# A change to a kernel

A Trainium2 kernel in raw Bass. Each change is traced through the code before it is run; then its result is given, and at the end why.

## The inputs

From the reference program:

~~~python
kernel_name = 'mk_adj_preln_d2_adj_r2_9c2e24'
_drawn_inputs = setup_inputs
def setup_inputs(seed: int=0):
    np.random.seed(seed)
    _w = jnp.asarray
    def _rec_inputs():
        import jax
        import jax.numpy as jnp
        _gk = jax.random.key(seed)
        x = -0.0005207 + 1.001 * jax.random.normal(jax.random.fold_in(_gk, 1), (4096, 128), jnp.float32)
        _w = (1.0 + jnp.arange(4096, dtype=jnp.float32)) ** (-0.5)
        _w = _w / _w.mean()
        _pij = jnp.clip(0.00390625 * _w[:, None] * _w[None, :], 0.0, 1.0)
        _a = jax.random.uniform(jax.random.fold_in(_gk, 2), (4096, 4096)) < _pij
        _a = jnp.logical_or(_a, jnp.eye(4096, dtype=bool))
        _af = _a.astype(jnp.float32)
        _af = _af * jax.random.uniform(jax.random.fold_in(_gk, 3), (4096, 4096), jnp.float32, 0.05, 1)
        adj = _af
        return (x, adj)
    x, adj = _rec_inputs()
    def _L0_gnn_setup():
        import jax, jax.numpy as jnp
        import numpy as np
        N = 4096
        D_IN = 128
        D_OUT = 128
        key = jax.random.key(seed)
        k1, k2, k3 = jax.random.split(key, 3)
        input = jax.random.normal(k1, (N, D_IN), dtype=jnp.float32)
        adjacencyMatrix = jax.random.uniform(k2, (N, N), dtype=jnp.float32)
        W = jax.random.normal(k3, (D_OUT, D_IN), dtype=jnp.float32) * (1.0 / np.sqrt(D_IN))
        return {'input': input, 'adjacencyMatrix': adjacencyMatrix, 'W': W}
    _L0_gnn_all = _L0_gnn_setup()
    _L0_gnn_in = {k: v for k, v in _L0_gnn_all.items() if k in ('W',)}
    del _L0_gnn_all
    def _L1_gnn_setup():
        import jax, jax.numpy as jnp
        import numpy as np
        N = 10000
        D = 128
        F = 128
        K = F // 8
        key = jax.random.key(seed)
        k1, k2, k3, k4, k5 = jax.random.split(key, 5)
        h = jax.random.normal(k1, (N, D), dtype=jnp.float32)
        adj = jax.random.uniform(k2, (N, N), dtype=jnp.float32)
        W1 = jax.random.normal(k3, (D, K), dtype=jnp.float32) * 0.05
        W2 = jax.random.normal(k4, (K, D, F), dtype=jnp.float32) * 0.05
        b = jax.random.normal(k5, (K, F), dtype=jnp.float32) * 0.05
        return {'h': h, 'adj': adj, 'W1': W1, 'W2': W2, 'b': b}
    _L1_gnn_all = _L1_gnn_setup()
    _L1_gnn_in = {k: v for k, v in _L1_gnn_all.items() if k in ('W1', 'W2', 'b')}
    del _L1_gnn_all
    return {'x': x, 'adj': adj, 'L0_gnn_W': _L0_gnn_in['W'], 'L1_gnn_W1': _L1_gnn_in['W1'], 'L1_gnn_W2': _L1_gnn_in['W2'], 'L1_gnn_b': _L1_gnn_in['b']}
def setup_inputs(seed=0):
    import zlib
    import numpy as np
    out = dict(_drawn_inputs(seed))
    spreads = {}
    factors = {}
    for name, (base, spread) in spreads.items():
        noise = np.random.default_rng([zlib.crc32(name.encode()), seed]).standard_normal(out[name].shape)
        drawn = base * np.exp(spread * noise) if base else spread * noise
        out[name] = jnp.asarray(drawn.astype(out[name].dtype))
    for name, factor in factors.items():
        out[name] = (out[name] * factor).astype(out[name].dtype)
    return out
~~~

## The kernel

This version passes the check below. Lines that stand in the diff are not repeated here, as marked.

~~~python
from contextlib import ExitStack
import concourse.bass as bass
from concourse import mybir
P = 128
# ... lines 5 to 10 stand in the diff
    def inc(self, instruction):
        instruction.then_inc(self.sem, 1)
        self.n += 1
    def wait(self, eng):
        eng.wait_ge(self.sem, self.base + self.n)
def two_graph_layers(nc, x_in, adj, adj_t, w_t, w1, w2, b, out):
    N, F = x_in.shape
    K = w1.shape[1]
    T = N // P
    CH = 512
    NC = N // CH
    G = CH // P
    R = 4
    KQ = CH // F
    Q = K // KQ
    UJ = 4
    NU = T // UJ
# ... lines 28 to 51 stand in the diff
        eps = sb("eps", [P, 1])
        zero = sb("zero", [P, 1])
        stats = sb("stats", [P, T, 6])
        tmp = sb("tmp", [P, 5, T])
        ln = sb("ln", [P, T, 2])
# ... lines 57 to 81 stand in the diff
        s_strip_read = sem("strip_read_by_vector")
        s_tail = sem("tail_product_ready")
        s_tail_added = sem("tail_added")
        s_rowps = sem("rowsum_in_psum")
        s_rows = sem("rowsum_ready")
        s_root = sem("root_ready")
        s_coef = sem("coefficients_ready")
        s_feat = sem("features_ready")
        s_step = sem("step_multiplied")
        s_v = sem("vector_steps")
        s_var = sem("variance_ready")
        s_std = sem("std_ready")
        s_evac = sem("propagated_out_of_psum_by_scalar")
        s_evacv = sem("propagated_out_of_psum_by_vector")
        s_pg = sem("propagated_group_copied")
        s_y = sem("y_ready")
        s_x1 = sem("x1_ready")
        s_passed = sem("scalar_wait_passed")
        s_var2 = sem("variance2_ready")
        s_std2 = sem("std2_ready")
        s_ln2 = sem("ln2_ready")
        s_h2 = sem("h2_ready")
        s_tr = sem("h2_transposed")
        s_h2t = sem("h2t_copied")
        s_nodeps = sem("node_in_psum")
# ... lines 107 to 114 stand in the diff
        s_res = sem("chunk_result_ready")
        s_out = sem("result_stored")
        block = ctx.enter_context(nc.Block())
        adj_u = adj_t.rearrange("(u j p) i -> u p j i", j=UJ, p=P)
        def tile(buf, t):
            return buf[:, t * P:(t + 1) * P]
        def at(buf, start, size):
            return buf[:, bass.ds(start, size)]
        @block.sync
        def _(sp):
            def load_rows(k):
                if k >= 2:
                    sp.wait_ge(s_natsum, k - 1)
                sp.dma_start(nat[k % 2][:, 0:N - k * P], adj[k * P:(k + 1) * P, k * P:N]).then_inc(s_nat[k % 2], 16)
            load_rows(0)
            sp.dma_start(xs[:, :].rearrange("p (t f) -> p t f", f=F),
                         x_in.rearrange("(t p) f -> p t f", p=P)).then_inc(s_x, 16)
            for k in range(T):
                if k >= R:
                    sp.wait_ge(s_step, k - R + 1)
                    sp.wait_ge(s_strip_read, k - R + 1)
# ... lines 136 to 171 stand in the diff
                nc.scalar.activation(nat[k % 2][:, 0:n], nat[k % 2][:, 0:n], ACT.Copy,
                                     accum_out=natsum[:, k:k + 1]).then_inc(s_natsum, 1)
            act.wait_ge(s_var, 1)
            nc.scalar.activation(tmp[:, 0, :], tmp[:, 4, :], ACT.Sqrt, bias=zero[:, 0:1]).then_inc(s_std, 1)
            sum_rows(0)
            for k in range(T):
                act.wait_ge(s_rows, k + 1)
                nc.scalar.activation(root[:, k:k + 1], rows[:, k:k + 1], ACT.Sqrt,
                                     bias=zero[:, 0:1]).then_inc(s_root, 1)
                act.wait_ge(s_coef, k + 1)
                if k >= 2:
                    act.wait_ge(s_step, k - 1)
                nc.scalar.activation(feat[:, k % 2, :], tile(xs, k), ACT.Relu, scale=coef[:, k % 2, 0:1],
# ... lines 185 to 190 stand in the diff
            act.wait_ge(s_evac, 4)
            act.wait_ge(s_evacv, 3)
            act.wait_ge(s_tail_added, T)
# ... lines 194 to 231 stand in the diff
            def then(instruction, step):
                step.inc(instruction)
                step.wait(dve)
            def variance(st, n, step):
                total, gap, sq, var = tmp[:, 1, 0:n], tmp[:, 2, 0:n], tmp[:, 3, 0:n], tmp[:, 4, 0:n]
                step.inc(nc.vector.tensor_tensor(total, st[:, 0:n, 1], st[:, 0:n, 4], ALU.add))
                step.inc(nc.vector.tensor_tensor(gap, st[:, 0:n, 1], st[:, 0:n, 4], ALU.subtract))
                then(nc.vector.tensor_tensor(sq, st[:, 0:n, 2], st[:, 0:n, 5], ALU.add), step)
                then(nc.vector.tensor_scalar(sq, sq, 1.0 / F, EPS, ALU.mult, ALU.add), step)
                then(nc.vector.tensor_tensor(gap, gap, gap, ALU.mult), step)
                return nc.vector.scalar_tensor_tensor(out=var, in0=gap, scalar=0.25, in1=sq, op0=ALU.mult, op1=ALU.add)
            def inverse_root(square, rt, dst, s, step):
                then(nc.vector.reciprocal(dst, rt), step)
                then(nc.vector.tensor_tensor(s, dst, dst, ALU.mult), step)
                then(nc.vector.tensor_tensor(s, s, square, ALU.mult), step)
                then(nc.vector.tensor_scalar(s, s, -0.5, 1.5, ALU.mult, ALU.add), step)
                then(nc.vector.tensor_tensor(dst, dst, s, ALU.mult), step)
            def ln_scales(n, dst, step):
                rstd = tmp[:, 0, 0:n]
                inverse_root(tmp[:, 4, 0:n], tmp[:, 0, 0:n], tmp[:, 2, 0:n], tmp[:, 3, 0:n], step)
                rstd = tmp[:, 2, 0:n]
                step.inc(nc.vector.tensor_copy(dst[:, 0:n, 0], rstd))
                return nc.vector.scalar_tensor_tensor(out=dst[:, 0:n, 1], in0=tmp[:, 1, 0:n], scalar=-0.5, in1=rstd,
                                                      op0=ALU.mult, op1=ALU.mult)
            dve.wait_ge(s_x, 16)
            for t in range(T):
                v.inc(nc.vector.bn_stats(stats[:, t, :], tile(xs, t)))
            v.wait(dve)
            variance(stats, T, v).then_inc(s_var, 1)
            dve.wait_ge(s_std, 1)
            then(ln_scales(T, ln, v), v)
            def degree(k):
                dve.wait_ge(s_natsum, k + 1)
                if k == 0:
                    nc.vector.tensor_copy(rows[:, 0:1], natsum[:, 0:1]).then_inc(s_rows, 1)
                else:
                    dve.wait_ge(s_rowps, k)
                    nc.vector.tensor_tensor(rows[:, k:k + 1], psrow, natsum[:, k:k + 1], ALU.add).then_inc(s_rows, 1)
                dve.wait_ge(s_root, k + 1)
                inverse_root(rows[:, k:k + 1], root[:, k:k + 1], deg[:, k:k + 1], dnew[:, 0:1], v)
                if k >= 2:
                    dve.wait_ge(s_feat, k - 1)
                nc.vector.tensor_scalar(coef[:, k % 2, :], ln[:, k, :], deg[:, k:k + 1], None,
                                        ALU.mult).then_inc(s_coef, 1)
            degree(0)
            tail_sum = prop_t[:, N - CH:N]
            for k in range(T):
                strip = ring[k % R]
                dve.wait_ge(s_ring[k % R], 16 * (k // R + 1))
                if k + 1 < T:
                    if k == 0:
                        ins = nc.vector.tensor_copy(part_blk[:, 1, :], tile(strip, 1))
                    else:
                        v.wait(dve)
                        if k >= 2:
                            dve.wait_ge(s_rowps, k - 1)
                        ins = nc.vector.tensor_tensor(part_blk[:, (k + 1) % 2, :], tile(part, k + 1),
                                                      tile(strip, k + 1), ALU.add)
                    ins.then_inc(s_part, 1)
                if k + 2 < T:
                    rest = slice((k + 2) * P, N)
                    if k == 0:
                        v.inc(nc.vector.tensor_copy(part[:, rest], strip[:, rest]))
                    else:
                        v.inc(nc.vector.tensor_tensor(part[:, rest], part[:, rest], strip[:, rest], ALU.add))
                dve.wait_ge(s_tail, k + 1)
                if k == 0:
                    nc.vector.tensor_copy(tail_sum, tail[:, :]).then_inc(s_tail_added, 1)
                else:
                    dve.wait_ge(s_tail_added, k)
                    nc.vector.tensor_tensor(tail_sum, tail_sum, tail[:, :], ALU.add).then_inc(s_tail_added, 1)
                v.wait(dve)
                dve.wait_ge(s_part, min(k + 1, T - 1))
# ... lines 305 to 310 stand in the diff
            def prep_x1(g, step):
                dve.wait_ge(s_y, g + 1)
                for t in range(G):
                    xt = at(xs, g * CH + t * P, P)
                    step.inc(nc.vector.scalar_tensor_tensor(out=xt, in0=tile(ps_y, t), scalar=at(deg, g * G + t, 1),
                                                            in1=xt, op0=ALU.mult, op1=ALU.add))
                step.wait(dve)
                dve.sem_inc(s_x1, 1)
                for t in range(G):
# ... lines 320 to 366 stand in the diff
                assert step.n == per, (step.n, per)
# ... lines 368 to 383 stand in the diff
                pe.wait_ge(s_feat, k + 1)
                nc.tensor.matmul(tail[:, :], f, strip[:, N - CH:N], start=True, stop=True).then_inc(s_tail, 1)
                for c in range(NC - 1):
                    if c == 3 and not last:
                        pe.wait_ge(s_part, k + 1)
                        pe.wait_ge(s_tail_added, k + 1)
                        nc.tensor.matmul(psrow, part_blk[:, (j + 1) % 2, :], ones[:, 0:1], start=True,
                                         stop=True).then_inc(s_rowps, 1)
                    ins = nc.tensor.matmul(ps[c][:, :], f, strip[:, c * CH:(c + 1) * CH], start=first, stop=last)
                ins.then_inc(s_step, 1)
            for k in range(R):
                pe.wait_ge(s_ring[k], 16)
                step1(k, k, first=(k == 0))
            with pe.Fori(1, T // R - 1) as it:
                for j in range(R):
                    pe.wait_ge(s_ring[j], it * 16 + 16)
                    step1(it * R + j, j)
            for j in range(R):
                pe.wait_ge(s_ring[j], 16 * (T // R))
                step1(T - R + j, j, last=(j == R - 1))
            pe.wait_ge(s_w, 64)
            def y_product(g, first=False):
                if not first:
                    pe.wait_ge(s_x1, g)
                pe.wait_ge(s_pg, g + 1)
                for t in range(G):
                    ins = nc.tensor.matmul(tile(ps_y, t), tile(prop_g, t), w_ts[:, :], start=True, stop=True)
                ins.then_inc(s_y, 1)
            def transposes(g):
                pe.wait_ge(s_h2, (g + 1) * G)
# ... lines 414 to 445 stand in the diff
            group(0, 0, first=True)
            group(1, 1)
            with pe.Fori(1, NC // 2 - 1) as it:
                group(it * 2, 0)
# ... lines 450 to 456 stand in the diff
                    pe.wait_ge(s_res, c - 1)
                pe.wait_ge(s_relu, c + 1)
# ... lines 459 to 481 stand in the diff
    import numpy as np
    import concourse.bacc as bacc
    from concourse.bass_utils import run_bass_kernel_spmd
    adj = np.asarray(adj)
    arrays = {
        "x": np.ascontiguousarray(x),
        "adj": np.ascontiguousarray(adj),
        "adj_t": np.ascontiguousarray(adj.T),
        "w_t": np.ascontiguousarray(np.asarray(L0_gnn_W).T),
        "w1": np.ascontiguousarray(L1_gnn_W1),
        "w2": np.ascontiguousarray(L1_gnn_W2),
        "b": np.ascontiguousarray(L1_gnn_b),
    }
    nc = bacc.Bacc("TRN2", target_bir_lowering=False, num_devices=1)
    args = [nc.dram_tensor(n, a.shape, mybir.dt.from_np(a.dtype), kind="ExternalInput").ap() for n, a in arrays.items()]
    out = nc.dram_tensor("out", arrays["x"].shape, F32, kind="ExternalOutput").ap()
    two_graph_layers(nc, *args, out)
    result = run_bass_kernel_spmd(nc, [arrays], core_ids=[0])
    return result.results[0]["out"]
~~~

## The check

Each version is built for the chip and then run in the instruction-level simulator with its race detector on. The run must end, and the outputs must be finite and agree with the reference within bounds. A version can fail by a data race, a semaphore race, a deadlock, NaN or inf, wrong values, a read of memory that it has not written, or a refusal by the build. The simulator fills memory that was never written with NaN and refuses most reads of bytes that still belong to an earlier tile.

## Change 1, to the kernel above

~~~diff
--- before.py
+++ after.py
@@ -5,6 +5,7 @@
 ALU = mybir.AluOpType
 ACT = mybir.ActivationFunctionType
 F32 = mybir.dt.float32
+F32R = mybir.dt.float32r
 class Steps:
     def __init__(self, sem, base=0):
         self.sem, self.base, self.n = sem, base, 0
@@ -28,24 +29,20 @@
     EPS = 1e-5
     assert F == P and NC == 8 and NU == 8 and T % R == 0
     with ExitStack() as ctx:
-        def sb(name, shape):
-            return ctx.enter_context(nc.sbuf_tensor(name, shape, F32))
+        def sb(name, shape, dtype=F32):
+            return ctx.enter_context(nc.sbuf_tensor(name, shape, dtype))
         def sem(name):
             return ctx.enter_context(nc.semaphore(name))
-        big = sb("big", [P, 2 * NU * UJ * CH])
-        ring = [big[:, s * N:(s + 1) * N] for s in range(R)]
-        nat = [big[:, (R + s) * N:(R + s + 1) * N] for s in range(2)]
-        unit = [big[:, s * UJ * CH:(s + 1) * UJ * CH].rearrange("p (j i) -> p j i", j=UJ) for s in range(2 * NU)]
+        def alloc(stack, name, shape, dtype=F32):
+            return stack.enter_context(nc.sbuf_tensor(name, shape, dtype))
         xs = sb("xs", [P, N])
-        part = sb("part", [P, N])
-        mixed = part
         prop_t = sb("prop_t", [P, N])
         node_t = prop_t[0:K, :]
+        w2_raw = prop_t[:, 0:K * F]
         part_blk = sb("part_blk", [P, 2, P])
         feat = sb("feat", [P, 2, F])
-        w2s = sb("w2s", [P, K * F])
         w_ts = sb("w_ts", [P, F])
-        w1s = sb("w1s", [P, K])
+        w1_raw = sb("w1_raw", [P, K])
         bs = sb("bs", [K, F])
         ident = sb("ident", [P, P])
         ones = sb("ones", [P, 2])
@@ -57,25 +54,46 @@
         natsum = sb("natsum", [P, T])
         rows = sb("rows", [P, T])
         root = sb("root", [P, T])
-        inv = sb("inv", [P, T])
         dnew = sb("dnew", [P, 2])
         deg = sb("deg", [P, T])
         coef = sb("coef", [P, 2, 2])
-        prop_g = sb("prop_g", [P, CH])
         ln2 = sb("ln2", [P, G, 2])
-        h2 = sb("h2", [P, CH])
-        h2t = sb("h2t", [P, 2, CH])
         node = sb("node", [P, 2, G * K])
-        mix = sb("mix", [P, 2, F])
         act2 = sb("act2", [P, 2, CH])
+        with ExitStack() as early:
+            w2_hi = alloc(early, "w2_hi", [P, K * F], F32R)
+            w2_lo = alloc(early, "w2_lo", [P, K * F], F32R)
+            w1_hi = alloc(early, "w1_hi", [P, P], F32R)
+            w1_lo = alloc(early, "w1_lo", [P, P], F32R)
+            prop_g = alloc(early, "prop_g", [P, CH])
+            h2 = alloc(early, "h2", [P, CH])
+            h2_hi = alloc(early, "h2_hi", [P, 2, CH], F32R)
+            h2_lo = alloc(early, "h2_lo", [P, 2, CH], F32R)
+            prods = alloc(early, "prods", [P, 2, 2 * KQ * F])
+            accs = alloc(early, "accs", [P, 2, 2, F])
+            sums = alloc(early, "sums", [P, 2, F])
+        adj_hi = sb("adj_hi", [P, 2, UJ * CH], F32R)
+        adj_lo = sb("adj_lo", [P, 2, UJ * CH], F32R)
+        sb("until_the_end_of_stage_2_buffers", [P, 1024 + 512 + 256])
+        with ExitStack() as early:
+            pieces = alloc(early, "pieces", [P, (R + 2) * N])
+            part = alloc(early, "part", [P, N])
+        ring = [pieces[:, s * N:(s + 1) * N] for s in range(R)]
+        nat = [pieces[:, (R + s) * N:(R + s + 1) * N] for s in range(2)]
+        units = sb("units", [P, NU * UJ * CH])
+        unit = [units[:, s * UJ * CH:(s + 1) * UJ * CH] for s in range(NU)]
+        mixed_hi = sb("mixed_hi", [P, N], F32R)
+        mixed_lo = sb("mixed_lo", [P, N], F32R)
         ps = [ctx.enter_context(nc.psum_tensor(f"ps{i}", [P, CH], F32)) for i in range(8)]
         tail, psrow = ps[7], ps[7][:, 0:1]
         ps_y, ps_t, ps_node, ps_node_t = ps[4], ps[5], ps[6], ps[7]
+        def scalar_banks(t):
+            return [0] if t % 2 == 0 else [0, 1]
         s_x = sem("x_landed")
         s_w = sem("weights_landed")
         s_nat = [sem(f"nat_landed{i}") for i in range(2)]
         s_ring = [sem(f"strip_landed{i}") for i in range(R)]
-        s_unit = [sem(f"unit_landed{i}") for i in range(2 * NU)]
+        s_unit = [sem(f"unit_landed{i}") for i in range(NU)]
         s_const = sem("constants_set")
         s_natsum = sem("natural_part_summed")
         s_part = sem("part_block_ready")
@@ -107,8 +125,19 @@
         s_node = sem("node_copied")
         s_node_t = sem("node_t_copied")
         s_prod = sem("mix_products_ready")
-        s_prod_read = sem("mix_products_read")
+        s_bank = [sem(f"mix_bank_read{q}") for q in range(Q)]
+        s_prods = sem("scalar_products_ready")
+        s_accs = sem("vector_sums_ready")
+        s_pool = sem("pool_steps")
+        s_sum = sem("tile_mixed")
+        s_mix_hi = sem("mixed_hi_ready")
         s_mixed = sem("mixed_ready")
+        s_w_split = sem("weights_hi_ready")
+        s_w_lo = sem("weights_lo_ready")
+        s_h2t_lo = sem("h2t_lo_ready")
+        s_hi = sem("unit_hi_ready")
+        s_lo = sem("unit_lo_ready")
+        s_pass = sem("pool_wait_passed")
         s_um = sem("unit_multiplied")
         s_relu = sem("chunk_activated")
         s_back = sem("chunk_transposed_back")
@@ -136,36 +165,59 @@
                 sp.dma_start(ring[k % R], adj_t[k * P:(k + 1) * P, :]).then_inc(s_ring[k % R], 16)
                 if k + 1 < T:
                     load_rows(k + 1)
-            def load_unit(c, u, slot):
-                sp.dma_start(unit[slot], adj_u[u][:, :, bass.ds(c * CH, CH)]).then_inc(s_unit[slot], 16)
-            sp.wait_ge(s_natsum, T)
+            def load_unit(c, u):
+                sp.dma_start(unit[u].rearrange("p (j i) -> p j i", j=UJ),
+                             adj_u[u][:, :, bass.ds(c * CH, CH)]).then_inc(s_unit[u], 16)
+            sp.wait_ge(s_step, T)
+            sp.wait_ge(s_strip_read, T)
             for u in range(NU):
-                load_unit(1, u, NU + u)
-            sp.wait_ge(s_step, T)
-            for u in range(NU):
-                load_unit(0, u, u)
-            with sp.Fori(1, NC // 2) as it:
-                for h in range(2):
-                    for u in range(NU):
-                        sp.wait_ge(s_um, it * (2 * NU) + (h * NU + u + 1 - 2 * NU))
-                        load_unit(it * 2 + h, u, h * NU + u)
+                load_unit(0, u)
+            with sp.Fori(1, NC) as c:
+                for u in range(NU):
+                    sp.wait_ge(s_lo, c * NU + (u + 1 - NU))
+                    load_unit(c, u)
             sp.wait_ge(s_out, 16 * NC)
         @block.gpsimd
         def _(pool):
             nc.gpsimd.memset(eps[:, :], EPS).then_inc(s_const, 1)
             nc.gpsimd.memset(zero[:, :], 0.0).then_inc(s_const, 1)
+            nc.gpsimd.memset(w1_hi[:, K:P].bitcast(F32), 0.0).then_inc(s_const, 1)
+            nc.gpsimd.memset(w1_lo[:, K:P].bitcast(F32), 0.0).then_inc(s_const, 1)
             nc.gpsimd.memset(ones[:, :], 1.0).then_inc(s_const, 1)
             nc.gpsimd.memset(ident[:, :], 0.0).then_inc(s_const, 1)
-            pool.wait_ge(s_const, 4)
+            pool.wait_ge(s_const, 6)
             nc.gpsimd.affine_select(out=ident[:, :], in_=ident[:, :], compare_op=ALU.not_equal, fill=1.0, base=0,
                                     pattern=[[-1, P]], channel_multiplier=1).then_inc(s_const, 1)
+            def merge(g, t, step):
+                idx = g * G + t
+                p, a = prods[:, t % 2, :], accs[:, t % 2, :, :]
+                pool.wait_ge(s_accs, idx + 1)
+                step.inc(nc.gpsimd.tensor_tensor(a[:, 0, :], a[:, 0, :], a[:, 1, :], ALU.add))
+                pool.wait_ge(s_prods, idx + 1)
+                n = len(scalar_banks(t)) * KQ
+                while n > 1:
+                    n //= 2
+                    step.inc(nc.gpsimd.tensor_tensor(p[:, 0:n * F], p[:, 0:n * F], p[:, n * F:2 * n * F], ALU.add))
+                    step.wait(pool)
+                nc.gpsimd.tensor_tensor(sums[:, t % 2, :], a[:, 0, :], p[:, 0:F], ALU.add).then_inc(s_sum, 1)
+                pool.wait_ge(s_mix_hi, idx + 1)
+                pool.sem_inc(s_pass, 1)
+                dst = bass.ds(g * CH + t * P, P)
+                nc.gpsimd.tensor_tensor(mixed_lo[:, dst], sums[:, t % 2, :], mixed_hi[:, dst].bitcast(F32),
+                                        ALU.subtract).then_inc(s_mixed, 1)
+            with pool.Fori(0, NC) as g:
+                per = sum(1 + (len(scalar_banks(t)) * KQ).bit_length() - 1 for t in range(G))
+                step = Steps(s_pool, g * per)
+                for t in range(G):
+                    merge(g, t, step)
+                assert step.n == per
         @block.scalar
         def _(act):
             act.dma_start(w_ts[:, :], w_t).then_inc(s_w, 16)
-            act.dma_start(w1s[:, :], w1).then_inc(s_w, 16)
+            act.dma_start(w1_raw[:, :], w1).then_inc(s_w, 16)
             act.dma_start(bs[:, :], b).then_inc(s_w, 16)
-            act.dma_start(w2s[:, :].rearrange("c (k f) -> c k f", f=F), w2.rearrange("k c f -> c k f")).then_inc(s_w, 16)
-            act.wait_ge(s_const, 5)
+            act.dma_start(w2_raw.rearrange("c (k f) -> c k f", f=F), w2.rearrange("k c f -> c k f")).then_inc(s_w, 16)
+            act.wait_ge(s_const, 7)
             def sum_rows(k):
                 n = N - k * P
                 act.wait_ge(s_nat[k % 2], 16 * (k // 2 + 1))
@@ -185,6 +237,11 @@
                                      bias=coef[:, k % 2, 1:2]).then_inc(s_feat, 1)
                 if k + 1 < T:
                     sum_rows(k + 1)
+                if k == T // 2:
+                    act.wait_ge(s_w, 64)
+                    nc.scalar.activation(w2_hi[:, :], w2_raw, ACT.Copy).then_inc(s_w_split, 1)
+                    nc.scalar.activation(w1_hi[:, 0:K], w1_raw[:, :], ACT.Copy).then_inc(s_w_split, 1)
+            act.wait_ge(s_w_lo, 2)
             act.wait_ge(s_step, T)
             for c in range(0, NC - 1, 2):
                 nc.scalar.activation(prop_t[:, c * CH:(c + 1) * CH], ps[c][:, :], ACT.Copy).then_inc(s_evac, 1)
@@ -194,38 +251,105 @@
             def pass_wait(semaphore, value):
                 act.wait_ge(semaphore, value)
                 act.sem_inc(s_passed, 1)
-            def prep(g, par, first):
+            def copy_group(g, first=False):
                 if not first:
                     pass_wait(s_y, g)
                 nc.scalar.activation(prop_g[:, :], at(prop_t, g * CH, CH), ACT.Copy).then_inc(s_pg, 1)
+            def std(g):
                 act.wait_ge(s_var2, g + 1)
                 nc.scalar.activation(tmp[:, 0, 0:G], tmp[:, 4, 0:G], ACT.Sqrt, bias=zero[:, 0:1]).then_inc(s_std2, 1)
+            def normed(g, first=False):
                 if not first:
                     act.wait_ge(s_tr, g)
                 pass_wait(s_ln2, g + 1)
                 for t in range(G):
                     nc.scalar.activation(tile(h2, t), at(xs, g * CH + t * P, P), ACT.Relu, scale=ln2[:, t, 0:1],
                                          bias=ln2[:, t, 1:2]).then_inc(s_h2, 1)
+            def high_part(g, par, slot_used=True):
                 act.wait_ge(s_tr, g + 1)
-                if not first:
+                if slot_used:
                     act.wait_ge(s_prod, (g - 1) * (Q * G))
-                nc.scalar.activation(h2t[:, par, :], ps_t[:, :], ACT.Copy).then_inc(s_h2t, 1)
+                nc.scalar.activation(h2_hi[:, par, :], ps_t[:, :], ACT.Copy).then_inc(s_h2t, 1)
+            def copy_node_t(g):
                 pass_wait(s_nodeps, g + 1)
                 nc.scalar.activation(node_t[:, bass.ds(g * CH, CH)], ps_node_t[0:K, :], ACT.Copy).then_inc(s_node_t, 1)
-            prep(0, 0, True)
-            prep(1, 1, False)
-            with act.Fori(1, NC // 2) as it:
-                prep(it * 2, 0, False)
-                prep(it * 2 + 1, 1, False)
-            def finish(c, h):
+            def products(g, par, t, first=False):
+                if not first:
+                    act.wait_ge(s_sum, g * G + (t - 1))
+                act.wait_ge(s_node, g + 1)
+                for q in scalar_banks(t):
+                    act.wait_ge(s_prod, g * (Q * G) + (t * Q + q + 1))
+                    for kk in range(KQ):
+                        k = q * KQ + kk
+                        ins = nc.scalar.activation(prods[:, t % 2, k * F:(k + 1) * F], ps[q][:, kk * F:(kk + 1) * F],
+                                                   ACT.Copy, scale=node[:, par, t * K + k:t * K + k + 1])
+                    ins.then_inc(s_bank[q], 1)
+                act.wait_ge(s_bank[q], q_uses(g, t))
+                act.sem_inc(s_prods, 1)
+            def mix_high(g, t):
+                pass_wait(s_sum, g * G + (t + 1))
+                nc.scalar.activation(mixed_hi[:, bass.ds(g * CH + t * P, P)], sums[:, t % 2, :],
+                                     ACT.Copy).then_inc(s_mix_hi, 1)
+            def q_uses(g, t):
+                return g * G + (t + 1)
+            def group(g, par, first=False, last=False, slot_used=True):
+                if not last:
+                    copy_group(g + 1)
+                products(g, par, 0, first)
+                if not first:
+                    mix_high(g - 1, G - 1)
+                products(g, par, 1, first)
+                mix_high(g, 0)
+                if not last:
+                    std(g + 1)
+                products(g, par, 2)
+                mix_high(g, 1)
+                if not last:
+                    normed(g + 1)
+                    high_part(g + 1, 1 - par, slot_used)
+                products(g, par, 3)
+                mix_high(g, 2)
+                if not last:
+                    copy_node_t(g + 1)
+            copy_group(0, first=True)
+            std(0)
+            normed(0, first=True)
+            high_part(0, 0, slot_used=False)
+            copy_node_t(0)
+            group(0, 0, first=True, slot_used=False)
+            group(1, 1)
+            with act.Fori(1, NC // 2 - 1) as it:
+                group(it * 2, 0)
+                group(it * 2 + 1, 1)
+            group(NC - 2, 0)
+            group(NC - 1, 1, last=True)
+            mix_high(NC - 1, G - 1)
+            act.wait_ge(s_prod, Q * T)
+            act.wait_ge(s_mixed, T)
+            def activate(c, h):
                 act.wait_ge(s_um, c * NU + NU)
                 nc.scalar.activation(act2[:, h, :], ps[h][:, :], ACT.Relu).then_inc(s_relu, 1)
+            def store(c):
                 act.wait_ge(s_res, c + 1)
                 act.dma_start(out.rearrange("(t p) f -> p t f", p=P)[:, bass.ds(c * G, G), :],
                               at(xs, c * CH, CH).rearrange("p (t f) -> p t f", f=F)).then_inc(s_out, 16)
-            with act.Fori(0, NC // 2) as it:
-                finish(it * 2, 0)
-                finish(it * 2 + 1, 1)
+            def chunk(c, h, first=False):
+                for u in range(NU):
+                    if not (first and u < 2):
+                        act.wait_ge(s_um, c * NU + (u - 1))
+                    act.wait_ge(s_unit[u], c * 16 + 16)
+                    nc.scalar.activation(adj_hi[:, u % 2, :], unit[u], ACT.Copy).then_inc(s_hi, 1)
+                    if u == 1 and not first:
+                        activate(c - 1, 1 - h)
+                    if u == 5 and not first:
+                        store(c - 1)
+            chunk(0, 0, first=True)
+            chunk(1, 1)
+            with act.Fori(1, NC // 2) as it:
+                chunk(it * 2, 0)
+                chunk(it * 2 + 1, 1)
+            activate(NC - 1, 1)
+            store(NC - 1)
         @block.vector
         def _(dve):
             v = Steps(s_v)
@@ -305,6 +429,12 @@
                 dve.sem_inc(s_strip_read, 1)
                 if k + 1 < T:
                     degree(k + 1)
+                if k == T // 2 + 1:
+                    dve.wait_ge(s_w_split, 2)
+                    nc.vector.tensor_tensor(w2_lo[:, :], w2_raw, w2_hi[:, :].bitcast(F32),
+                                            ALU.subtract).then_inc(s_w_lo, 1)
+                    nc.vector.tensor_tensor(w1_lo[:, 0:K], w1_raw[:, :], w1_hi[:, 0:K].bitcast(F32),
+                                            ALU.subtract).then_inc(s_w_lo, 1)
             dve.wait_ge(s_step, T)
             for c in range(1, NC - 1, 2):
                 nc.vector.tensor_copy(prop_t[:, c * CH:(c + 1) * CH], ps[c][:, :]).then_inc(s_evacv, 1)
@@ -320,47 +450,66 @@
                     step.inc(nc.vector.bn_stats(stats[:, t, :], at(xs, g * CH + t * P, P)))
                 step.wait(dve)
                 variance(stats, G, step).then_inc(s_var2, 1)
+            def prep_ln(g, step):
                 dve.wait_ge(s_std2, g + 1)
                 then(ln_scales(G, ln2, step), step)
                 dve.sem_inc(s_ln2, 1)
             def prep_node(g, par):
+                dve.wait_ge(s_h2t, g + 1)
+                nc.vector.tensor_tensor(h2_lo[:, par, :], ps_t[:, :], h2_hi[:, par, :].bitcast(F32),
+                                        ALU.subtract).then_inc(s_h2t_lo, 1)
+            def copy_node(g, par):
                 dve.wait_ge(s_nodeps, g + 1)
                 nc.vector.tensor_copy(node[:, par, :], ps_node[:, 0:G * K]).then_inc(s_node, 1)
-            def combine(g, par, t, step):
+            def combine(g, par, t, step, first=False):
+                idx = g * G + t
+                if not first:
+                    dve.wait_ge(s_sum, idx - 1)
+                n = 0
                 for q in range(Q):
+                    if q in scalar_banks(t):
+                        continue
                     dve.wait_ge(s_prod, g * (Q * G) + (t * Q + q + 1))
-                    if q == 0:
-                        dve.wait_ge(s_node, g + 1)
                     for kk in range(KQ):
                         k = q * KQ + kk
                         src = ps[q][:, kk * F:(kk + 1) * F]
                         nd = node[:, par, t * K + k:t * K + k + 1]
-                        o = mix[:, t % 2, :]
-                        if k == 0:
-                            then(nc.vector.tensor_scalar(o, src, nd, None, ALU.mult), step)
-                            continue
-                        dst = at(mixed, g * CH + t * P, P) if k == K - 1 else o
-                        ins = nc.vector.scalar_tensor_tensor(out=dst, in0=src, scalar=nd, in1=o, op0=ALU.mult,
-                                                             op1=ALU.add)
-                        if kk < KQ - 1:
-                            then(ins, step)
+                        acc = accs[:, t % 2, n % 2, :]
+                        if n < 2:
+                            step.inc(nc.vector.tensor_scalar(acc, src, nd, None, ALU.mult))
                         else:
-                            ins.then_inc(s_prod_read, 1)
-                            dve.wait_ge(s_prod_read, g * (Q * G) + (t * Q + q + 1))
-            def group(g, par, step, last=False):
-                combine(g, par, 0, step)
+                            dve.wait_ge(step.sem, step.base + (step.n - 1))
+                            step.inc(nc.vector.scalar_tensor_tensor(out=acc, in0=src, scalar=nd, in1=acc,
+                                                                    op0=ALU.mult, op1=ALU.add))
+                        n += 1
+                    if q < Q - 1:
+                        dve.wait_ge(step.sem, step.base + step.n)
+                        dve.sem_inc(s_bank[q], 1)
+                step.wait(dve)
+                dve.sem_inc(s_bank[Q - 1], 1)
+                dve.sem_inc(s_accs, 1)
+            def group(g, par, step, first=False, last=False):
+                combine(g, par, 0, step, first)
                 if not last:
                     prep_x1(g + 1, step)
-                combine(g, par, 1, step)
+                combine(g, par, 1, step, first)
+                if not last:
+                    prep_ln(g + 1, step)
                 combine(g, par, 2, step)
                 if not last:
                     prep_node(g + 1, 1 - par)
                 combine(g, par, 3, step)
+                if not last:
+                    copy_node(g + 1, 1 - par)
             prep_x1(0, v)
+            prep_ln(0, v)
             prep_node(0, 0)
-            base = v.n
-            with dve.Fori(0, NC // 2 - 1) as it:
-                per = 2 * (G * (K - Q) + PREP)
+            copy_node(0, 0)
+            group(0, 0, v, first=True)
+            group(1, 1, v)
+            per = 2 * (KQ * sum(Q - len(scalar_banks(t)) for t in range(G)) + PREP)
+            base = v.n - per
+            with dve.Fori(1, NC // 2 - 1) as it:
                 step = Steps(s_v, it * per + base)
                 group(it * 2, 0, step)
                 group(it * 2 + 1, 1, step)
@@ -368,16 +517,27 @@
             step = Steps(s_v, base + per * (NC // 2 - 1))
             group(NC - 2, 0, step)
             group(NC - 1, 1, step, last=True)
+            dve.wait_ge(s_hi, 1)
             def add_back(c, h):
                 dve.wait_ge(s_back, c + 1)
                 nc.vector.tensor_tensor(at(xs, c * CH, CH), ps[2 + h][:, :], at(xs, c * CH, CH),
                                         ALU.add).then_inc(s_res, 1)
-            with dve.Fori(0, NC // 2) as it:
-                add_back(it * 2, 0)
-                add_back(it * 2 + 1, 1)
+            def chunk(c, h, first=False):
+                for u in range(NU):
+                    dve.wait_ge(s_hi, c * NU + (u + 1))
+                    nc.vector.tensor_tensor(adj_lo[:, u % 2, :], unit[u], adj_hi[:, u % 2, :].bitcast(F32),
+                                            ALU.subtract).then_inc(s_lo, 1)
+                    if u == 3 and not first:
+                        add_back(c - 1, 1 - h)
+            chunk(0, 0, first=True)
+            chunk(1, 1)
+            with dve.Fori(1, NC // 2) as it:
+                chunk(it * 2, 0)
+                chunk(it * 2 + 1, 1)
+            add_back(NC - 1, 1)
         @block.tensor
         def _(pe):
-            pe.wait_ge(s_const, 5)
+            pe.wait_ge(s_const, 7)
             def step1(k, j, first=False, last=False):
                 f = feat[:, j % 2, :]
                 strip = ring[j]
@@ -414,32 +574,37 @@
                 for t in range(G):
                     ins = nc.tensor.transpose(tile(ps_t, t), tile(h2, t), ident[:, :])
                 ins.then_inc(s_tr, 1)
+            def three(dst, left, right, first=True, last=True):
+                (lh, ll), (rh, rl) = left, right
+                nc.tensor.matmul(dst, lh, rh, start=first, stop=False)
+                nc.tensor.matmul(dst, lh, rl, start=False, stop=False)
+                return nc.tensor.matmul(dst, ll, rh, start=False, stop=last)
             def nodes(g, par, first=False):
                 if not first:
                     pe.wait_ge(s_node_t, g)
-                pe.wait_ge(s_h2t, g + 1)
-                for t in range(G):
-                    nc.tensor.matmul(ps_node[:, t * K:(t + 1) * K], tile(h2t[:, par, :], t), w1s[:, :],
-                                     start=True, stop=True)
-                nc.tensor.matmul(ps_node_t[0:K, :], w1s[:, :], h2t[:, par, :], start=True, stop=True)\
-                    .then_inc(s_nodeps, 1)
+                pe.wait_ge(s_h2t_lo, g + 1)
+                h = (h2_hi[:, par, :], h2_lo[:, par, :])
+                for t in range(G):
+                    three(ps_node[:, t * K:(t + 1) * K], [tile(x, t) for x in h], (w1_hi[:, 0:K], w1_lo[:, 0:K]))
+                three(ps_node_t[:, :], (w1_hi[:, :], w1_lo[:, :]), h).then_inc(s_nodeps, 1)
             def mix_products(g, par, t, first=False):
                 for q in range(Q):
                     if not (first and t == 0):
-                        pe.wait_ge(s_prod_read, g * (Q * G) + ((t - 1) * Q + q + 1))
-                    nc.tensor.matmul(ps[q][:, :], tile(h2t[:, par, :], t), w2s[:, q * CH:(q + 1) * CH],
-                                     start=True, stop=True).then_inc(s_prod, 1)
+                        pe.wait_ge(s_bank[q], g * G + t)
+                    cols = slice(q * CH, (q + 1) * CH)
+                    three(ps[q][:, :], (tile(h2_hi[:, par, :], t), tile(h2_lo[:, par, :], t)),
+                          (w2_hi[:, cols], w2_lo[:, cols])).then_inc(s_prod, 1)
             def group(g, par, first=False, last=False):
                 if not last:
                     y_product(g + 1)
                 mix_products(g, par, 0, first)
                 mix_products(g, par, 1)
+                mix_products(g, par, 2)
                 if not last:
                     transposes(g + 1)
-                mix_products(g, par, 2)
+                mix_products(g, par, 3)
                 if not last:
                     nodes(g + 1, 1 - par)
-                mix_products(g, par, 3)
             y_product(0, first=True)
             transposes(0)
             nodes(0, 0, first=True)
@@ -450,7 +615,7 @@
                 group(it * 2 + 1, 1)
             group(NC - 2, 0)
             group(NC - 1, 1, last=True)
-            pe.wait_ge(s_prod_read, T * Q)
+            pe.wait_ge(s_mixed, T)
             pe.wait_ge(s_node_t, NC)
             def back(c, h, bank_used=True):
                 if bank_used:
@@ -459,23 +624,29 @@
                 for t in range(G):
                     ins = nc.tensor.transpose(tile(ps[2 + h], t), tile(act2[:, h, :], t), ident[:, :])
                 ins.then_inc(s_back, 1)
-            def chunk(c, h, uses, first=False, bank_used=True):
+            def chunk(c, h, first=False, bank_used=True):
                 nc.tensor.matmul(ps[h][:, :], bs[:, :], node_t[:, bass.ds(c * CH, CH)], start=True, stop=False)
                 for u in range(NU):
-                    pe.wait_ge(s_unit[h * NU + u], uses)
+                    mixed = [(tile(mixed_hi, u * UJ + j), tile(mixed_lo, u * UJ + j)) for j in range(UJ)]
+                    pe.wait_ge(s_hi, c * NU + (u + 1))
                     for j in range(UJ):
-                        ins = nc.tensor.matmul(ps[h][:, :], tile(mixed, u * UJ + j), unit[h * NU + u][:, j, :],
+                        for m in mixed[j]:
+                            nc.tensor.matmul(ps[h][:, :], m, adj_hi[:, u % 2, j * CH:(j + 1) * CH],
+                                             start=False, stop=False)
+                    pe.wait_ge(s_lo, c * NU + (u + 1))
+                    for j in range(UJ):
+                        ins = nc.tensor.matmul(ps[h][:, :], mixed[j][0], adj_lo[:, u % 2, j * CH:(j + 1) * CH],
                                                start=False, stop=(u == NU - 1 and j == UJ - 1))
                     ins.then_inc(s_um, 1)
-                    if u == 1 and not first:
+                    if u == 2 and not first:
                         back(c - 1, 1 - h, bank_used)
-            chunk(0, 0, 16, first=True)
-            chunk(1, 1, 16, bank_used=False)
-            chunk(2, 0, 32, bank_used=False)
-            chunk(3, 1, 32)
+            chunk(0, 0, first=True)
+            chunk(1, 1, bank_used=False)
+            chunk(2, 0, bank_used=False)
+            chunk(3, 1)
             with pe.Fori(2, NC // 2) as it:
-                chunk(it * 2, 0, it * 16 + 16)
-                chunk(it * 2 + 1, 1, it * 16 + 16)
+                chunk(it * 2, 0)
+                chunk(it * 2 + 1, 1)
             back(NC - 1, 1)
 PREP = 4 + 4 + 5 + 5 + 2
 def kernel(x, adj, L0_gnn_W, L1_gnn_W1, L1_gnn_W2, L1_gnn_b):
~~~

### Trace

1. The diff, hunk by hunk.
- Adds `F32R`.
- Drops `big`, `w2s`, `w1s`, `inv`, `mix`, `h2t`; `w2_raw` aliases `prop_t[:, 0:2048]`.
- Two scoped groups: `w2_hi` … `sums`, then `pieces` and `part`; `adj_hi`, `adj_lo` and a filler come after the first scope closes, `units`, `mixed_hi`, `mixed_lo` after the second.
- New semaphores: `s_bank[q]`, `s_prods`, `s_accs`, `s_pool`, `s_sum`, `s_mix_hi`, `s_hi`, `s_lo` and others.
- sync: eight unit slots, gated by `s_lo`, first loads gated by `s_step` and `s_strip_read`.
- gpsimd: `w1` pads, `merge`.
- scalar: weight split, `products`, `mix_high`, `high_part`, unit rounding, stores.
- vector: `w2_lo`, `w1_lo`, `h2_lo`, new `combine`, `copy_node`, `adj_lo`.
- tensor: `three`, new waits, reordered group.

2. Sizes. F=128, K=16, CH=512, KQ=4, Q=4, G=4, T=32, UJ=4. In fp32 elements per partition, the first scope holds: `w2_hi` 0–2048, `w2_lo` 2048–4096, `w1_hi` [P, P] 4096–4224, `w1_lo` 4224–4352, `prop_g` 4352–4864, `h2` 4864–5376, `h2_hi` 5376–6400, `h2_lo` 6400–7424, `prods` (2·2·512 = 2048) 7424–9472, `accs` 9472–9984, `sums` 9984–10240.

3. The scope closes and the bytes are handed out again: `adj_hi` 0–4096, `adj_lo` 4096–8192, then `sb("until_the_end_of_stage_2_buffers", [P, 1024 + 512 + 256])`, 1792 elements, 8192–9984. Does the filler reach the end of `sums`? It would need 2048. The shortfall is 256, exactly the two padded `w1` buffers of 128. So `pieces` starts at 9984, and so does `units` after it: `sums` is the same bytes as `unit[0][:, 0:256]`. This rests on the reuse that the filler's own name and the scoping presuppose.

4. Are the two lives apart in time? The sync engine runs `sp.wait_ge(s_step, T)`, `sp.wait_ge(s_strip_read, T)`, then `load_unit(0, 0)`, which writes all 2048 elements of `unit[0]`. That happens as stage 2 begins. `sums` is written in stage 2: `nc.gpsimd.tensor_tensor(sums[:, t % 2, :], a[:, 0, :], p[:, 0:F], ALU.add)`, after `s_accs` and `s_prods`, for all 32 tiles. The only waits on `s_unit[0]` are the scalar engine's in `chunk`, after `act.wait_ge(s_mixed, T)`. Nothing orders the DMA's writes with the Pool write of tile 0 in either direction. The Trainium skill's DMA page gives the completion semaphore as the only ordering for landed data, and none is waited for here. This is an unordered write against write, and against the reads of `sums` too. Whichever comes last, unit 0 of chunk 0 is also damaged, since the last sums overwrite its first 256 columns if the load landed early.

5. Do other aliases hold? `pieces` spans six N; `units` takes ring's 16384 elements, `mixed_hi` sits on `nat[0]`, `mixed_lo` on `nat[1]`. The unit loads wait for the matmuls (`s_step`) and Vector's reads (`s_strip_read`). Vector's `degree` waits for each of scalar's sums of `nat` through `s_natsum` before stage 2, and scalar's wait for `s_coef` and Pool's for `s_accs` carry that on. `part` is past `mixed_lo` and free. `adj_hi` over `w2_hi`/`w2_lo` is closed by `act.wait_ge(s_prod, Q * T)`; `adj_lo` over `h2` buffers and the start of `prods` by `act.wait_ge(s_mixed, T)` with Vector's `dve.wait_ge(s_hi, 1)`.

6. `w2_raw` in `prop_t`: the tail sum uses columns 3584 and up, so the ranges are disjoint. Evacuation by scalar waits `s_w_lo` 2; between Vector's own read and its own evacuation stand `v.wait(dve)` calls on later Vector steps, which cover that read, and scalar's reads were awaited through `s_w_split` 2. Closed.

7. The new `combine`, against the removed wait. The old code had `if q == 0: dve.wait_ge(s_node, g + 1)`. Now only `products` on scalar waits for `s_node`. Does Vector still wait for its own copy? `copy_node(0, 0)` issues `nc.vector.tensor_copy(node[:, par, :], ...)`, and the next engine work is `combine(0, 0, 0)`, whose first instruction is `tensor_scalar(acc, src, nd, ...)` with `nd = node[:, 0, 0*16+4:...]`. Its only wait is `s_prod` ≥ 2, for bank 1.

8. Might `s_prod` imply it? PE's `mix_products(0, 0, 0, first)` waits for nothing there, and `nodes` signalled `s_nodeps` before the copy, not after. For g=2, bank 1 waits `s_bank[1]` ≥ 8, met by scalar's t=3 read of group 1, still before the copy of group 2. `s_sum` ≥ 7 does not carry that copy's completion either. So no path carries the copy's completion. The Vector page of the Trainium skill says the DRAIN after each op does not make a same-engine read after write safe, and names a per-partition scalar operand read stale by the very next instruction, with no semaphore between, as a measured case. A second unordered access, in every group.

9. Counts. Pool: even t has one bank, 4 products, 1+2=3 steps; odd t has 8, 1+3=4; per = 14, as the assertion wants. Vector: banks 3, 2, 3, 2 times KQ gives 40, plus PREP 20, doubled 120; `base = v.n - per` makes trip it=1 start at `v.n`, and the tail at `base + 3*120`. These agree.

10. `s_bank[1]` is incremented by Vector on even t and scalar on odd t; the product of tile t waits g·4+t, so each increment precedes the next product and its reader. `act.wait_ge(s_bank[q], g*G+t+1)` for odd t needs that Vector's earlier increment came first, and PE's wait ensures it.

11. Deadlock? In group g, PE's `transposes(g+1)` follows products of t=2; scalar's `normed(g+1)` follows `products(2)`, then `high_part`, then Vector's `prep_node` after `combine(2)`, then `nodes`. Vector's `prep_x1(g+1)` needs `s_y` g+2, whose `s_pg` comes from `copy_group(g+1)` at the group's start. No cycle appears. Slots of `prods`, `accs`: both wait `s_sum` ≥ idx−1, the tile two earlier. Good.

12. Operands: Pool touches only SBUF; each `three` writes one PSUM bank of at most 512 columns, with `start` on the first. The `w1` pads are set before `pe.wait_ge(s_const, 7)`. Space is clear: about 42 KiB of standing buffers, 39 KiB, then 112 KiB.

13. Weighing: two unordered accesses stand, the `node` read without `s_node` and the unit 0 load over `sums`. Both exist whatever the timing. On a chip wrong values would likely follow from the overlap, but in the check the unordered accesses are met first, in stage 2's first group. The forecast is a data race.

Verdict before the run: it fails with a data race (chance of passing: 4 in 100).

### Result

The version failed with a data race.

~~~text
RaceCondition: Single-core race (core 0)
READ(node) without proper synchronization with prior op WRITE(node) which is DVE instruction #390, but this READ is only synchronized with DVE instructions through #389.
Prior Instruction I-2423 : DVE TensorCopy wait:S[node_in_psum]>=1 out=[dt.float32@node_set:[[128, 128], [1, 64]]] in=[dt.float32@ps6_set:[[512, 128], [1, 64]]]  update:S[node_copied]++1
Current Instruction I-2425 : DVE TensorScalarPtr wait:S[mix_products_ready]>=2 out=[dt.float32@accs_set:[[512, 128], [1, 128]]] in=[dt.float32@ps1_set:[[512, 128], [1, 128]], dt.float32@node_set+4:[[128, 128], [1, 1]]] op0=AluOpType.mult reverse0=False op1=AluOpType.bypass reverse1=False apply_transpose=False is_tensor_scalar_addr=False is_scalar_tensor_tensor=False is_tensor_tensor_scan=False negate_second_output=False  update:S[vector_steps]++1
~~~

## Trying a fix

Steps 7 and 8 found it: `copy_node(0, 0)` is the write I-2423, and I-2425 reads `node_set+4` after waiting only for `mix_products_ready`. The repair restores the `s_node` wait in `combine`. Steps 3 and 4 found the overlap of `sums`; the filler needs 1280, 512 and 256.

~~~diff
--- before.py
+++ after.py
@@ -75,5 +75,5 @@
         adj_hi = sb("adj_hi", [P, 2, UJ * CH], F32R)
         adj_lo = sb("adj_lo", [P, 2, UJ * CH], F32R)
-        sb("until_the_end_of_stage_2_buffers", [P, 1024 + 512 + 256])
+        sb("until_the_end_of_stage_2_buffers", [P, 1280 + 512 + 256])
         with ExitStack() as early:
             pieces = alloc(early, "pieces", [P, (R + 2) * N])
@@ -463,4 +463,5 @@
                 nc.vector.tensor_copy(node[:, par, :], ps_node[:, 0:G * K]).then_inc(s_node, 1)
             def combine(g, par, t, step, first=False):
+                dve.wait_ge(s_node, g + 1)
                 idx = g * G + t
                 if not first:
~~~

Each `combine` of group g now waits for the copy of that group, which Vector has issued before it, so no cycle arises and no `s_v` count changes. The filler of 2048 elements puts `pieces` and `units` at 10240, just past `sums`, and costs 1 KiB per partition, well inside the space. The stage 3 waits recount cleanly. What remains is a hidden fault in an untested later stage or in the float32r operands, so a pass is likely. Chance of passing: 82 in 100.

The patched version passed the check.

The run confirms both hunks together; the version was not run on a chip. The patch cures the `node` race: Vector waits for its own copy. The wait before each tile repeats what tile 0 of a group settles. Vector's first product of a group reads `node`, so it has to follow the copy in any case. One wait at the end of `copy_node` would serve as well. No run tested the filler hunk alone, so its need rests on the arithmetic.

## Why change 1 failed

The deciding rule, which the Trainium skill's VectorE page also gives, is that program order on one engine does not make a read after a write safe. In the kernel before the change, the removed `if q == 0: dve.wait_ge(s_node, g + 1)` gave the protection.

The page measured stale scalar operands on trn2 when producer and consumer are consecutive. Here PE must run `y_product(1)` and two bank products after `s_nodeps`, so the copy has likely landed by then; harm on a chip is unclear and not run.

The trace in hindsight. Steps 7 and 8 decided it and name the reported pair.

Step 4 is false in "Whichever comes last, unit 0 of chunk 0 is also damaged": if the load lands last, unit 0 is intact and only `sums` values not yet read suffer. Step 8 is false in "still before the copy of group 2": `s_bank[1]` = 8 comes from scalar's products of group 1, t=3, which nothing orders with that copy. The conclusion stands, since that path does not carry the completion of the copy of group 2.

The overlap of steps 3 and 4 recounts: 1792 against 2048, short by 256. The failing run stopped before showing it; in the patched version the filler is 1280 + 512 + 256 = 2048 and the overlap is gone. That version's pass supports step 11's finding of no cycle.

To carry over. When a loop of a compute engine is rewritten and a block holding a wait goes, check each operand that the removed wait covered, scalar operands included, for a wait on its producer before its new first read, even when the same engine wrote it just before.
